# A change to a kernel

A Trainium2 kernel in raw Bass. Each change is traced through the code before it is run; then its result is given, and at the end why.

## The inputs

From the reference program:

~~~python
kernel_name = 'mk_seq_preln_d2_jaxref_r8_13ab1d'
~~~

The reference program's inputs, by name, type and shape:

~~~text
L0_attn_q: float32 [4, 256, 512]
L0_attn_w_qkv: float32 [6144, 512]
L0_attn_w_dense: float32 [512, 4096]
L0_ffn_A: float32 [64, 16, 512]
L0_ffn_B: float32 [64, 512, 16]
L0_ffn_Wr: float32 [64, 512]
L1_attn_Wq: float32 [4096, 512]
L1_attn_Wk: float32 [1024, 512]
L1_attn_Wv: float32 [1024, 512]
L1_attn_Wo: float32 [512, 4096]
L1_attn_q_norm_w: float32 [128]
L1_attn_k_norm_w: float32 [128]
L1_ffn_gate_q: int32 [1792, 512]
L1_ffn_gate_absmax: float32 [14336]
L1_ffn_up_q: int32 [1792, 512]
L1_ffn_up_absmax: float32 [14336]
L1_ffn_down_q: int32 [512, 1792]
L1_ffn_down_absmax: float32 [14336]
~~~

## The kernel

This version passes the check below. Parts that the changes do not touch are left out, as marked.

~~~python
import numpy as np
import concourse.bass as bass
from concourse import mybir
from contextlib import ExitStack
F32 = mybir.dt.float32
F32R = mybir.dt.float32r
I32 = mybir.dt.int32
ALU = mybir.AluOpType
ACT = mybir.ActivationFunctionType
AX = mybir.AxisListType
P = 128
BATCH, SEQ, D = 4, 256, 512
TOK = BATCH * SEQ
NT = TOK // P
DC = D // P
HALF = 512
GROUPS, HEADS = 8, 4
HD = 128
EXPERTS, RANK, TOPK = 64, 16, 16
ER = EXPERTS * RANK
EC = ER // P
FF = 1792
MT = FF // P
LN_EPS, RMS_EPS = 1e-5, 1e-6
MASKED = -1e30
TAKEN = -3e38
SCALE = float(np.float32(1.0) / np.sqrt(np.float32(HD)))
LORA_SCALE = 32.0 / RANK
K, Q0, Q1, Q2, Q3, V = range(6)
WT = 6
EARLY = 2 * MT
# ... lines 32 to 35 left out
def nf4_lines():
    def fused(q, scale, bias):
        return np.float32(np.float64(q) * np.float64(scale) + np.float64(bias))
    def in_two(q, scale, bias):
        return np.float32(np.float32(np.float32(q) * scale) + bias)
    def near(v, count):
        up = down = np.float32(v)
        yield up
        for _ in range(count):
            up, down = np.nextafter(up, np.float32(np.inf)), np.nextafter(down, np.float32(-np.inf))
            yield up
            yield down
    lines = []
    for sign, first in ((1, 8), (1, 10), (1, 12), (1, 14), (-1, 0), (-1, 2), (-1, 4), (-1, 6)):
        ends = [(q - 7, np.float32(sign) * NF4[q]) for q in (first, first + 1)]
        found = None
        for scale in near(ends[1][1] - ends[0][1], 60):
            for bias in near(float(ends[0][1]) - ends[0][0] * float(scale), 60):
                if all(fused(q, scale, bias) == v for q, v in ends):
                    both = all(in_two(q, scale, bias) == v for q, v in ends)
                    if found is None or both:
                        found = (float(scale), float(bias), both)
                    if both:
                        break
            if found is not None and found[2]:
                break
        lines.append(found[:2])
    return lines
def alibi_slopes():
    start = 2 ** (-2 ** (-(np.log2(GROUPS * HEADS) - 3)))
    return [float(np.float32(start * start ** i)) for i in range(GROUPS * HEADS)]
def slot_steps(b, rms, projects, first=False):
    half = 0 if b in (1, 2) else 1
    ahead = 0 if b == 0 else 1
    tiles = [K, Q0, Q1] if b in (1, 3) else [Q2, Q3, V]
    if not projects:
        tiles = []
    t = [("tile", x, half, ahead) for x in tiles]
    s = [] if first else [("pt_split",)]
    dequants = projects and not rms and not first
    if dequants:
        s += [("dq_lines", 0)]
    norms = [b - 2] if not projects and b >= 2 else []
    s += norm_begin(norms, "pool") if norms else []
    if projects or b == 1:
        s += [("scores", 0), ("mask", 0), ("max", 0, 0)] + t[0:1] + [("max", 1, 0)]
    s += [("exp", 0), ("normalise", 0)]
    s += t[1:2] + ([] if rms and not first else [("exp", 1)])
    roots = rms and b in (1, 3) and (projects or b == 1)
    if roots:
        s += [("q_rms_turn", 1 if b == 1 else 0)]
    s += [] if first else [("pv",)]
    if rms and not first:
        s += [("exp", 1)]
    if roots:
        s += [("roots", 1 if b == 1 else 0)]
    if rms and tiles and tiles[0] == K:
        s += [("k_rms", half)]
    s += t[2:3] + [("normalise", 1)]
    if dequants:
        s += [("dq_lines", 1), ("dq_top", 0)]
    ahead = not projects and b < 3
    if ahead and not roots:
        s += [("scores", 1)]
    s += [] if first else [("out", 0)]
    if ahead and not roots:
        s += [("mask", 1), ("max", 0, 1), ("max", 1, 1)]
    s += [("norm_write", batch, "act") for batch in norms]
    if tiles and tiles[-1] == V:
        s += [("v_turn", half)]
    if roots:
        s += [("k_norm", 1 if b == 1 else 0)]
    if dequants:
        s += [("dq_top", 1), ("dq_value",)]
    if not projects and rms and b in (1, 2):
        s += [("ffn_hi", k) for k in (2 * b - 2, 2 * b - 1)] + [("ffn_lo", k) for k in (2 * b - 2, 2 * b - 1)]
    s += [] if first else [("out", 1)]
    if not projects:
        s += [("scores", 1), ("mask", 1), ("max", 0, 1), ("max", 1, 1)] if ahead and roots else []
        s += [("norm_turn", batch) for batch in norms]
    if rms and tiles:
        s += [("q_rms", half, 0 if tiles[0] == K else 1)]
    if first and not rms:
        s += [("dq_first",)]
    return s + [("transpose",)]
def norm_begin(batches, who):
    s = [("norm_stats", batches), ("norm_root", batches, who)]
    return s + ([("norm_write", batches[0], "dve")] if who == "dve" else [])
def lead_steps(rms):
    if rms:
        return norm_begin([3], "dve") + [
            ("tile", K, 0, 0), ("tile", V, 0, 0), ("tile", Q0, 0, 0), ("norm_turn", 3), ("k_rms", 0),
            ("tile", Q1, 0, 0), ("v_turn", 0), ("q_rms", 0, 0), ("tile", Q2, 0, 0), ("tile", Q3, 0, 0), ("q_rms", 0, 1),
            ("tile", K, 1, 0), ("q_rms_turn", 0), ("roots", 0), ("tile", Q0, 1, 0), ("k_norm", 0), ("k_rms", 1),
            ("tile", Q1, 1, 0), ("q_rms", 1, 0)]
    s = norm_begin([0, 1], "dve") + [("norm_turn", 0), ("norm_write", 1, "dve"), ("norm_turn", 1)]
    s += norm_begin([2, 3], "dve") + [("tile", K, 0, 0), ("norm_turn", 2), ("norm_write", 3, "dve")]
    s += [("tile", Q0, 0, 0), ("norm_turn", 3)] + [("tile", x, 0, 0) for x in (Q1, Q2, Q3, V)] + [("v_turn", 0)]
    return s + [("tile", x, 1, 0) for x in (K, Q0, Q1)]
def tail_steps():
    return [("pt_split",)] + norm_begin([2], "pool") + [("pv",), ("norm_write", 2, "act"), ("out", 0), ("out", 1),
                                                        ("norm_turn", 2)]
RING_STEPS = ("tile", "k_rms", "v_turn", "q_rms", "q_rms_turn", "k_norm", "out")
NORM_STEPS = ("norm_stats", "norm_root", "norm_write", "norm_turn")
SIDE = 2
class Tally:
    def __init__(self):
        self.turns, self.n = 0, 0
    def up(self, by=1):
        self.n += by
    def value(self):
        return self.turns + self.n
class Ring(Tally):
    def __init__(self):
        super().__init__()
        self.mains, self.last = 0, [0, 0, 0]
    def take(self, side=False):
        bank = SIDE if side else self.mains % 2
        before = self.last[bank]
        self.up()
        self.mains += not side
        self.last[bank] = self.n
        return bank, before
def turn_loop(eng, count, grows, body):
    with eng.Fori(0, count) as i:
        starts = [t.n for t, _ in grows]
        for t, by in grows:
            t.turns = i * by
        body(i)
    for (t, by), n in zip(grows, starts):
        assert t.n == n + by, (t.n - n, by)
        t.turns, t.n = 0, n + by * count
        if isinstance(t, Ring):
            t.last = [v + by * (count - 1) for v in t.last]
def build(nc, x_in, w_attn, w_dense, lora_a, lora_wr, lora_b, norm_w, codes, absmax, kept, out):
    with ExitStack() as ctx:
        def sem(name):
            return ctx.enter_context(nc.semaphore(name))
        def sb(name, shape, dt=F32, scope=ctx):
            return scope.enter_context(nc.sbuf_tensor(name, shape, dt))
        def psum(name, shape):
            return ctx.enter_context(nc.psum_tensor(name, shape, F32))
        x = sb("x", [P, NT, D])
        xt_hi = sb("xt_hi", [P, DC, TOK], F32R)
        xt_lo = sb("xt_lo", [P, DC, TOK], F32R)
        ident = sb("ident", [P, P])
        xn = sb("xn", [P, 2, D])
        bn = sb("bn", [P, NT, 6])
        mv = sb("mv", [P, NT, 2])
        var_eps = sb("var_eps", [P, NT])
        rstd = sb("rstd", [P, NT])
        newton = sb("newton", [P, NT])
        shift = sb("shift", [P, NT])
        scores1 = psum("scores1", [P, HEADS, SEQ])
        scores0 = psum("scores0", [P, HEADS, P])
        turned = psum("turned", [P, 3, HEADS, P])
        ring = psum("ring", [P, 2, 512])
        s_x = [sem(f"s_x_loaded{t}") for t in range(NT)]
        s_ident = sem("s_ident")
        s_const = sem("s_const")
        s_norm_w = sem("s_norm_w")
        s_ring_full = sem("s_ring_full")
        s_ring_hi = sem("s_ring_hi")
        s_ring_free = sem("s_ring_free")
        s_xn = sem("s_xn")
        s_scores = sem("s_scores")
        s_max = sem("s_max")
        s_exp = sem("s_exp")
        s_prob = sem("s_prob")
        s_turned = sem("s_turned")
        s_pt_hi = sem("s_pt_hi")
        s_pt_lo = sem("s_pt_lo")
        s_pv = sem("s_pv")
        s_ot_hi = sem("s_ot_hi")
        s_ot_lo = sem("s_ot_lo")
        s_w_raw = [sem(f"s_w_raw{r}") for r in range(3)]
        s_wd_raw = [sem(f"s_wd_raw{r}") for r in range(2)]
        s_w = sem("s_w")
        s_wd = sem("s_wd")
        s_pool = sem("s_pool")
        s_dve = sem("s_dve")
        s_sq = sem("s_sq")
        s_sq_split = sem("s_sq_split")
        s_k_ready = sem("s_k_ready")
        s_roots = sem("s_roots")
        s_out = sem("s_out_stored")
        def mm3(o, l_hi, l_lo, r_hi, r_lo, start=True, stop=True):
            nc.tensor.matmul(o, l_lo, r_hi, start=start, stop=False)
            nc.tensor.matmul(o, l_hi, r_lo, start=False, stop=False)
            return nc.tensor.matmul(o, l_hi, r_hi, start=False, stop=stop)
        def as_f32(ap):
            return ap.bitcast(F32)
        pe_ring, act_ring, dve_ring, pool_ring = Ring(), Ring(), Ring(), Tally()
        ring_banks = [ring[:, 0, :], ring[:, 1, :], turned[:, 2, :, :].rearrange("p a b -> p (a b)")]
        act_hi, dve_hi, dve_chain, pool_chain = Tally(), Tally(), Tally(), Tally()
        act_sq, dve_sq, pool_sq, pe_sq = Tally(), Tally(), Tally(), Tally()
        pool_w, sp_w = Tally(), Tally()
        def hold(eng):
            eng.nop(nofuse=True)
        def dve_link(ins):
            ins.then_inc(s_dve, 1)
            dve_chain.up()
            nc.vector.wait_ge(s_dve, dve_chain.value())
        def pool_link(ins):
            ins.then_inc(s_pool, 1)
            pool_chain.up()
            nc.gpsimd.wait_ge(s_pool, pool_chain.value())
        def roots(eng, link, y, v, tmp):
            link(eng.tensor_scalar(y.bitcast(I32), v.bitcast(I32), -0.5, float(0x5F3759DF), ALU.mult, ALU.add))
            for _ in range(3):
                link(eng.tensor_tensor(tmp, y, y, ALU.mult))
                if eng is nc.vector:
                    link(eng.scalar_tensor_tensor(tmp, tmp, -0.5, v, ALU.mult, ALU.mult))
                    link(eng.scalar_tensor_tensor(y, tmp, 1.5, y, ALU.add, ALU.mult))
                else:
                    link(eng.tensor_tensor(tmp, tmp, v, ALU.mult))
                    link(eng.tensor_scalar(tmp, tmp, -0.5, 1.5, ALU.mult, ALU.add))
                    link(eng.tensor_tensor(y, y, tmp, ALU.mult))
        def pe_ring_bank(pe, side=False):
            bank, before = pe_ring.take(side)
            if not isinstance(pe_ring.turns, int) or before > 0:
                pe.wait_ge(s_ring_free, pe_ring.turns + before)
            return ring_banks[bank]
        def pe_ring_done(ins):
            ins.then_inc(s_ring_full, 1)
        def act_ring_tile(act, side=False):
            bank, _ = act_ring.take(side)
            act.wait_ge(s_ring_full, act_ring.value())
            return ring_banks[bank]
        def act_ring_hi(ins):
            ins.then_inc(s_ring_hi, 1)
            act_hi.up()
        def dve_ring_tile(dve, after_hi=False, side=False):
            bank, _ = dve_ring.take(side)
            if after_hi:
                dve_hi.up()
                dve.wait_ge(s_ring_hi, dve_hi.value())
            else:
                dve.wait_ge(s_ring_full, dve_ring.value())
            return ring_banks[bank]
        def dve_ring_free(ins):
            ins.then_inc(s_ring_free, 1)
        s_var = sem("s_var")
        s_shift = sem("s_shift")
        dve_normed, pe_normed, dve_vars, pool_vars, act_shifts = Tally(), Tally(), Tally(), Tally(), Tally()
        def dve_norm_stats(dve, batches):
            tiles = [t for b in batches for t in (2 * b, 2 * b + 1)]
            for t in tiles:
                if dve_normed.n < NT:
                    dve.wait_ge(s_x[t], 16)
                elif t == tiles[0]:
                    dve.wait_ge(s_ring_free, dve_ring.value())
                st = nc.vector.bn_stats(bn[:, t, :], x[:, t, :])
                dve_normed.up()
            dve_link(st)
            for t in tiles:
                st = nc.vector.bn_aggr(mv[:, t, :], bn[:, t, :])
            st.then_inc(s_var, 1)
        def norm_root(eng, link, batches):
            tiles = slice(2 * batches[0], 2 * batches[-1] + 2)
            link(eng.tensor_scalar(var_eps[:, tiles], mv[:, tiles, 1], LN_EPS, None, ALU.add))
            roots(eng, link, rstd[:, tiles], var_eps[:, tiles], newton[:, tiles])
        def dve_norm_write(b):
            for t in (2 * b, 2 * b + 1):
                nc.vector.tensor_scalar(xn[:, t % 2, :], x[:, t, :], mv[:, t, 0:1], rstd[:, t:t + 1],
                                  ALU.subtract, ALU.mult).then_inc(s_xn, 1)
        def dve_norm(dve, step):
            if step[0] == "norm_stats":
                dve_norm_stats(dve, step[1])
                dve_vars.up()
            elif step[0] == "norm_root" and step[2] == "dve":
                dve.wait_ge(s_var, dve_vars.value())
                norm_root(nc.vector, dve_link, step[1])
            elif step[0] == "norm_write" and step[2] == "dve":
                dve_norm_write(step[1])
            elif step[0] == "norm_turn":
                dve_norm_turn(dve, step[1])
        def pool_norm(pool, step):
            if step[0] == "norm_stats":
                pool_vars.up()
            elif step[0] == "norm_root" and step[2] == "pool":
                pool.wait_ge(s_var, pool_vars.value())
                norm_root(nc.gpsimd, pool_link, step[1])
                tiles = slice(2 * step[1][0], 2 * step[1][-1] + 2)
                pool_link(nc.gpsimd.tensor_tensor(shift[:, tiles], mv[:, tiles, 0], rstd[:, tiles], ALU.mult))
                nc.gpsimd.tensor_scalar(shift[:, tiles], shift[:, tiles], -1.0, 0.0, ALU.mult,
                                        ALU.add).then_inc(s_shift, 1)
            elif step[0] == "norm_turn":
                pool_ring.up(2)
        def pe_norm_turn(pe, b):
            for t in range(2 * b, 2 * b + 2):
                tile = pe_ring_bank(pe)
                pe_normed.up()
                pe.wait_ge(s_xn, pe_normed.value())
                for c in range(DC):
                    ins = nc.tensor.transpose(tile[:, c * P:(c + 1) * P], xn[:, t % 2, c * P:(c + 1) * P],
                                              ident[:, :])
                pe_ring_done(ins)
            xt_at[b] = pe_ring.n
        def act_norm(act, step):
            if step[0] == "norm_root" and step[2] == "pool":
                act_shifts.up()
            elif step[0] == "norm_write" and step[2] == "act":
                act.wait_ge(s_shift, act_shifts.value())
                act.wait_ge(s_ring_free, act_ring.value())
                for t in (2 * step[1], 2 * step[1] + 1):
                    nc.scalar.activation(xn[:, t % 2, :], x[:, t, :], ACT.Identity, bias=shift[:, t:t + 1],
                                         scale=rstd[:, t:t + 1]).then_inc(s_xn, 1)
            elif step[0] == "norm_turn":
                act_norm_turn(act, step[1])
        xt_at = [0] * BATCH
        def act_norm_turn(act, b):
            for t in range(2 * b, 2 * b + 2):
                tile = act_ring_tile(act)
                act_ring_hi(nc.scalar.copy(xt_hi[:, :, t * P:(t + 1) * P],
                                           tile.rearrange("p (c q) -> p c q", c=DC)))
        def dve_norm_turn(dve, b):
            for t in range(2 * b, 2 * b + 2):
                tile = dve_ring_tile(dve, after_hi=True)
                at = slice(t * P, (t + 1) * P)
                dve_ring_free(nc.vector.tensor_tensor(
                    xt_lo[:, :, at], tile.rearrange("p (c q) -> p c q", c=DC), as_f32(xt_hi[:, :, at]),
                    ALU.subtract))
        w_raw = sb("w_raw", [P, 3, DC * P])
        w_hi = sb("w_hi", [P, WT, DC, P], F32R)
        w_lo = sb("w_lo", [P, WT, DC, P], F32R)
        wd_raw = sb("wd_raw", [P, 2, D])
        wd_hi = sb("wd_hi", [P, HEADS, D], F32R)
        wd_lo = sb("wd_lo", [P, HEADS, D], F32R)
        tri = sb("tri", [P, P])
        pick = sb("pick", [P, 2 * P], F32R)
        rel = sb("rel", [P, SEQ + P])
# ... lines 368 to 376 left out
        def dequant_buffers(scope, name):
            lv = sb(f"lv_{name}", [P, 8, D], F32, scope)
            deq = sb(f"deq_{name}", [P, 2, D], F32, scope)
            return lv, deq
        def code_buffers(scope, name):
            code = sb(f"code_{name}", [P, 2, D], F32, scope)
            am = sb(f"absmax_{name}", [P, 2, D], F32, scope)
            return code, am
        def sp_load_codes(sp, j, par, code, am):
            sp.dma_start(code[:, par, :].bitcast(I32), codes[j, :, :]).then_inc(s_codes[par], 16)
            for side in range(2):
                sp.dma_start(am[64 * side:64 * side + 64, par, :],
                             absmax[j, side, :].partition_broadcast(64)).then_inc(s_codes[par], 16)
        def pool_centre(pool, count, par, code):
            pool.wait_ge(s_codes[par], 48 * count)
            hold(nc.gpsimd)
            nc.gpsimd.tensor_scalar(code[:, par, :], code[:, par, :].bitcast(I32), -7.0, 1.0, ALU.add,
                                    ALU.mult).then_inc(s_centred, 1)
        def act_lines(act, j, par, half, code, lv):
            if half == 0:
                act.wait_ge(s_centred, j + 1)
            for q in range(4 * half, 4 * half + 4):
                scale, offset = lines[q]
                ins = nc.scalar.activation(lv[:, q, :], code[:, par, :], ACT.Copy, bias=offset, scale=scale)
            ins.then_inc(s_lines, 1)
        def dve_top(dve, j, half, lv):
            at = 4 * half
            dve.wait_ge(s_lines, 2 * j + half + 1)
            dve_link(nc.vector.scalar_tensor_tensor(lv[:, at:at + 2, :], lv[:, at:at + 2, :], 0.0,
                                                    lv[:, at + 2:at + 4, :], ALU.max, ALU.max))
            nc.vector.tensor_tensor(lv[:, at, :], lv[:, at, :], lv[:, at + 1, :], ALU.max).then_inc(s_tops, 1)
        def pool_value(pool, j, par, lv, deq, am):
            pool.wait_ge(s_tops, 2 * j + 2)
            hold(nc.gpsimd)
            pool_link(nc.gpsimd.tensor_tensor(deq[:, par, :], lv[:, 0, :], lv[:, 4, :], ALU.subtract))
            nc.gpsimd.tensor_tensor(deq[:, par, :], deq[:, par, :], am[:, par, :], ALU.mult).then_inc(s_deq, 1)
        RING_TURN = [2 * WT + 2 + 2 * BATCH, 2 * WT + 2 + 2 * BATCH + 2 + 4 + 2 + 2]
        def split_steps(pool, dst_hi, dst_lo, src, sem_done):
            hold(nc.gpsimd)
            pool_link(nc.gpsimd.tensor_scalar(dst_hi, src, 1.0, 0.0, ALU.mult, ALU.add))
            nc.gpsimd.tensor_tensor(dst_lo, src, as_f32(dst_hi), ALU.subtract).then_inc(sem_done, 1)
        ROWS = HEADS + 1
        def attention(layer, scope):
# ... lines 420 to 430 left out
            p0 = sb(f"p0{layer}", [P, HEADS, P], F32, scope)
            p1 = sb(f"p1{layer}", [P, HEADS, SEQ], F32, scope)
            pt_hi = sb(f"pt_hi{layer}", [P, 3, HEADS, P], F32R, scope)
            pt_lo = sb(f"pt_lo{layer}", [P, 3, HEADS, P], F32R, scope)
            ot_hi = sb(f"ot_hi{layer}", [P, 2, HEADS, P], F32R, scope)
            ot_lo = sb(f"ot_lo{layer}", [P, 2, HEADS, P], F32R, scope)
            negmax = sb(f"negmax{layer}", [P, 2, HEADS], F32, scope)
            bias = sb(f"bias{layer}", [P, 2, HEADS], F32, scope)
            sums = sb(f"sums{layer}", [P, 2, HEADS], F32, scope)
            rsum = sb(f"rsum{layer}", [P, 2, HEADS], F32, scope)
# ... lines 441 to 454 left out
            def q_slot(b, k):
                return slice(b * SEQ + k * P, b * SEQ + (k + 1) * P)
# ... lines 457 to 459 left out
            def pe_steps(pe, steps, g, b):
                n = None if b is None else S0 + 4 * g + b
                pe_ring.last = [pe_ring.n] * 3
                for step in steps:
                    if step[0] == "tile":
                        _, X, half, ahead = step
                        tile = pe_ring_bank(pe)
                        if b is None and X == K:
                            pe.wait_ge(s_ring_free, xt_at[2 * half + 1])
                        if half == 0:
                            pe.wait_ge(s_w, WT * (GROUPS * layer + g + ahead) + X + 1)
# ... lines 471 to 513 left out
                    elif step[0] == "v_turn":
                        tile = pe_ring_bank(pe, side=True)
                        pe.wait_ge(s_ring_free, pe_ring.turns + v_at[0])
                        for q in range(HALF // P):
                            ins = nc.tensor.transpose(tile[:, q * P:(q + 1) * P], vt[:, q * P:(q + 1) * P],
# ... lines 519 to 538 left out
                    elif step[0] == "q_rms_turn":
# ... lines 540 to 543 left out
                        else:
                            pe.wait_ge(s_ring_free, pe_ring.value() - 1)
                        hold(nc.tensor)
                        for q in range(HALF // P):
# ... lines 548 to 560 left out
                    elif step[0] == "transpose":
# ... lines 562 to 566 left out
                        for k in range(2):
                            if k == 1:
                                pe.wait_ge(s_ring_free, pe_ring.turns + pe_ring.last[SIDE])
                            for h in range(HEADS):
                                ins = nc.tensor.transpose(turned[:, 1 + k, h, :],
# ... lines 572 to 627 left out
            def dve_steps(dve, steps, g, b):
                n = None if b is None else S0 + 4 * g + b
                for step in steps:
# ... lines 631 to 720 left out
                    elif step[0] == "roots":
                        half = step[1]
                        dve.wait_ge(s_ring_free, dve_ring.turns + dve_ms[0])
                        roots(nc.vector, dve_link, root[:, half, :, :], ms[:, :, :], ms_tmp[:, :, :])
                        dve_link(nc.vector.reciprocal(ms[:, :, :], root[:, half, :, :]))
                        group = 0 if b is None else g if half == 1 else g + 1
                        of_group = slopes[:, bass.ds(HEADS * group, HEADS)] if not isinstance(group, int) else \
                            slopes[:, HEADS * group:HEADS * group + HEADS]
                        dve_roots.up()
# ... lines 730 to 740 left out
            def pool_steps(pool, steps, g, b, refill=True, final=False):
                if b is not None:
                    squares_used[0] = pool_ring.n
                for step in steps:
# ... lines 745 to 750 left out
                    if step[0] == "tile":
                        _, X, half, ahead = step
                        if rms and X != V:
                            pool_sq.up()
                            part = half if X == K else (half + 1 + X - Q0) % 2
                            pool.wait_ge(s_sq, pool_sq.value())
                            if squares_used[0]:
# ... lines 758 to 762 left out
                    elif step[0] == "k_norm":
                        cols = slice(step[1] * HALF, (step[1] + 1) * HALF)
                        keys = k_raw[:, step[1], :]
                        pool.wait_ge(s_ring_free, pool_ring.value())
                        hold(nc.gpsimd)
                        nc.gpsimd.tensor_scalar(kt_f[:, 2 * step[1]:2 * step[1] + 2, :],
                                                keys.rearrange("p (b s) -> p b s", b=2)[:, :, 0:P],
                                                1.0, 0.0, ALU.mult, ALU.add)
                        split_steps(pool, kt_hi[:, cols], kt_lo[:, cols], keys, s_k_ready)
                    elif step == ("out", 1) and b == 0 and g is not GROUPS:
                        pool.wait_ge(s_ring_full, pool_ring.value())
                        pool_split_wd(pool)
                    elif step[0] == "dq_first":
                        pool_centre(pool, 1, 0, code)
                    elif step[0] == "dq_value":
                        pool.wait_ge(s_kept, 16 * (4 * g + b - 1) + 16)
                        pool_value(pool, 4 * g + b - 1, (b - 1) % 2, lv, deq, am)
                        if not (final and b == 0):
                            pool_centre(pool, 2 * g + b // 2 + 1, b % 2, code)
                    elif step[0] == "ffn_lo":
                        ffn_lo(pool, step[1])
            def sp_keep(sp, g, b, final):
                j, par = 4 * g + b - 1, (b - 1) % 2
                sp.wait_ge(s_deq, j + 1)
                sp.dma_start(kept[j, :, :], deq[:, par, :]).then_inc(s_kept, 16)
                if not (final and b in (0, 3)):
                    sp_load_codes(sp, j + 2, par, code, am)
            def sp_steps(sp, steps, g, b, refill=True, final=False):
                for step in steps:
                    if step[0] == "tile" and step[2] == 1 and refill:
                        sp_load_w(sp, step[1], GROUPS * layer + g + step[3] + 1)
                    elif step == ("out", 1) and b == 0 and g is not GROUPS:
                        sp_load_wd(sp, GROUPS * layer + g)
                        if not rms:
                            sp_keep(sp, g, b, final)
                    elif step[0] == "dq_first":
                        for j in range(2):
                            sp_load_codes(sp, j, j, code, am)
                    elif step[0] == "dq_value" and b != 0:
                        sp_keep(sp, g, b, final)
            def walk(eng, do, grows, pool_like=False):
                do(eng, lead_steps(rms), 0, None)
                do(eng, slot_steps(0, rms, True, first=True), 0, 0)
                last = GROUPS - 1
                def turn(g, **more):
                    for b in (1, 2, 3):
                        do(eng, slot_steps(b, rms, True), g, b, **more)
                    do(eng, slot_steps(0, rms, True), g + 1, 0, **more)
                if pool_like:
                    turn_loop(eng, last - 1, grows, turn)
                    turn(last - 1, refill=not rms, final=True)
                else:
                    turn_loop(eng, last, grows, turn)
                if do is pe_steps:
                    last_slots[layer] = pe_ring.n
                for b in (1, 2, 3):
                    do(eng, slot_steps(b, rms, False), last, b)
                do(eng, tail_steps(), GROUPS, 0)
            hi_turn = 2 * (WT - 1 - rms) + 2
            def pe(eng):
                walk(eng, pe_steps, [(pe_ring, ring_turn), (pe_sq, 10 * rms), (pe_roots, 2 * rms)])
            def act(eng):
                walk(eng, act_steps, [(act_ring, ring_turn), (act_hi, hi_turn),
                                      (act_sq, 10 * rms)])
            def dve(eng):
                walk(eng, dve_steps, [(dve_ring, ring_turn), (dve_hi, hi_turn),
                                      (dve_chain, 4 * (3 + 2) + (22 if rms else 4 * 2)),
                                      (dve_sq, 10 * rms), (dve_roots, 2 * rms)])
            def pool(eng):
                if layer == 0:
                    nc.gpsimd.memset(deq[:, :, :], 0.0).then_inc(s_kept, 32)
                    for X in range(WT):
                        pool_split_w(eng, X)
                else:
                    eng.wait_ge(s_ring_full, attention_starts[1])
                pool_split_wd(eng)
                walk(eng, pool_steps, [(pool_ring, ring_turn), (pool_chain, WT + HEADS + (12 if rms else 4)),
                                       (pool_sq, 10 * rms), (pool_w, 2), (pool_wd, 2)], True)
            def sp(eng):
                if layer == 0:
                    for X in range(WT):
                        sp_load_w(eng, X, 0)
                sp_load_wd(eng, GROUPS * layer)
                walk(eng, sp_steps, [(sp_w, WT), (sp_wd, HEADS)], True)
            return pe, act, dve, pool, sp
        pool_wd, sp_wd = Tally(), Tally()
        def pool_split_w(pool, X):
            if X % 3 == 0:
                pool_w.up()
            pool.wait_ge(s_w_raw[X % 3], 16 * pool_w.value())
            split_steps(pool, w_hi[:, X, :, :], w_lo[:, X, :, :],
                        w_raw[:, X % 3, :].rearrange("p (c d) -> p c d", c=DC), s_w)
        def pool_split_wd(pool):
            for h in range(HEADS):
                if h % 2 == 0:
                    pool_wd.up()
                pool.wait_ge(s_wd_raw[h % 2], 16 * pool_wd.value())
                split_steps(pool, wd_hi[:, h, :], wd_lo[:, h, :], wd_raw[:, h % 2, :], s_wd)
        def sp_load_w(sp, X, group):
            if not (isinstance(sp_w.turns, int) and sp_w.n < 3):
                sp.wait_ge(s_w, sp_w.value() - 2)
            sp_w.up()
            sp.dma_start(w_raw[:, X % 3, :], w_attn[group, X, :, :]).then_inc(s_w_raw[X % 3], 16)
        def sp_load_wd(sp, group):
            for h in range(HEADS):
                if not (isinstance(sp_wd.turns, int) and sp_wd.n < 2):
                    sp.wait_ge(s_wd, sp_wd.value() - 1)
                sp_wd.up()
                sp.dma_start(wd_raw[:, h % 2, :], w_dense[group, h, :, :]).then_inc(s_wd_raw[h % 2], 16)
# ... lines 872 to 888 left out
        AW = EXPERTS + ER
        UNITS = ER // 256
        def expert_steps():
# ... lines 892 to 894 left out
            s = [("split_a", 0)] + head(0) + [("split_a", p) for p in range(1, UNITS + 1)] + [("router", 0)]
            s += norm_begin([3], "pool") + ranks(0)[0:2] + [("norm_write", 3, "act")] + ranks(0)[2:4] + head(1)
            s += [("norm_turn", 3)]
            s += gated(0) + [("router", 1)] + [("split_b", p) for p in range(UNITS)] + ranks(1) + [("out", 0)]
            s += head(2) + gated(1) + [("router", 2)] + norm_begin([0], "pool") + ranks(2)
            s += [("norm_write", 0, "act"), ("out", 1), ("norm_turn", 0)] + head(3) + gated(2)
            s += [("router", 3)] + norm_begin([1], "pool") + ranks(3)
# ... lines 902 to 904 left out
        def experts(scope):
# ... lines 906 to 929 left out
            def piece(step):
                p = step[1]
                if step[0] == "split_b":
                    at = slice(2 * p, 2 * p + 2)
                    return b_raw[:, at, :], b_hi[:, at, :], b_lo[:, at, :], s_lora_raw[1], UNITS + 1 + p + 1
                at = slice(EXPERTS + 256 * (p - 1), EXPERTS + 256 * p) if p else slice(0, EXPERTS)
                return a_raw[:, :, at], a_hi[:, :, at], a_lo[:, :, at], s_lora_raw[0], p + 1
            def sp(eng):
                eng.wait_ge(s_ring_full, last_slots[0])
                eng.wait_ge(s_kept, 16 * EARLY + 32)
                eng.dma_start(a_raw[:, :, 0:EXPERTS], lora_wr).then_inc(s_lora_raw[0], 16)
                eng.dma_start(a_raw[:, :, EXPERTS:AW], lora_a).then_inc(s_lora_raw[0], 16)
                eng.wait_ge(s_split, UNITS + 1)
                eng.dma_start(b_raw, lora_b).then_inc(s_lora_raw[1], 16)
            def pe(eng):
                scores_at = 0
                for step in expert_steps():
                    b = step[1]
                    if step[0] == "scores":
                        tokens = slice(b * SEQ, (b + 1) * SEQ)
                        tile = pe_ring_bank(eng)
                        if b == 0:
                            eng.wait_ge(s_split, 1)
                        eng.wait_ge(s_ring_free, xt_at[b])
                        for c in range(DC):
                            ins = mm3(tile[0:EXPERTS, 0:SEQ], a_hi[:, c, 0:EXPERTS], a_lo[:, c, 0:EXPERTS],
# ... lines 956 to 958 left out
                    elif step[0] == "turn_scores":
                        eng.wait_ge(s_ring_free, scores_at)
                        if b:
                            eng.wait_ge(s_top, b)
# ... lines 963 to 1016 left out
            def act(eng):
                out_at = 0
                for step in expert_steps():
                    b = step[1]
                    if step[0] in ("split_a", "split_b"):
                        raw, hi, _, landed, count = piece(step)
                        if count == 1:
                            eng.wait_ge(s_ring_free, attention_tiles[0])
                        eng.wait_ge(landed, 32 if landed is s_lora_raw[0] else 16)
                        nc.scalar.copy(hi, raw).then_inc(s_split_hi, 1)
                    elif step[0] == "scores":
# ... lines 1028 to 1064 left out
            def pool(eng):
                eng.wait_ge(s_ring_free, attention_tiles[0])
                ones = ranks[0:EXPERTS, EC // 2:EC, :].rearrange("p c d -> p (c d)")
                pool_link(nc.gpsimd.memset(ones, 1.0))
# ... lines 1069 to 1116 left out
            def router(eng, b):
# ... lines 1118 to 1121 left out
                dve_link(ins)
                nc.vector.tensor_scalar(top_neg[:, :], top[:, :, 0, 0], -1.0, None, ALU.mult).then_inc(s_top, 1)
                for k in range(2):
                    for t in range(2):
# ... lines 1126 to 1142 left out
        TILES = 6
        LAST = MT // 2 - 1
# ... lines 1145 to 1157 left out
        def ffn_source(k):
            return ffn_in["stage"][:, k, :] if k < 4 else ffn_in["deq"][:, k - 4, :]
        def ffn_hi(act, k, i=0):
            if k < 4:
                act.wait_ge(s_staged[k], 16 * (i + 1))
            else:
                act.wait_ge(s_deq, EARLY + 2 * i + k - 4 + 1)
            nc.scalar.copy(wq_hi[:, k, :], ffn_source(k)).then_inc(s_wq_hi, 1)
        def ffn_lo(pool, k, i=0):
            pool.wait_ge(s_wq_hi, TILES * i + k + 1)
            hold(nc.gpsimd)
            nc.gpsimd.tensor_tensor(wq_lo[:, k, :], ffn_source(k), as_f32(wq_hi[:, k, :]),
                                    ALU.subtract).then_inc(s_wq, 1)
        def nf4(scope):
# ... lines 1172 to 1184 left out
            def tops(par, ahead):
                return [("top", par, 0, ahead), ("top", par, 1, ahead), ("value", par, ahead)]
            def splits(ahead, *tiles):
                return [("hi", k, ahead) for k in tiles] + [("lo", k, ahead) for k in tiles]
            opening = [("centre", 0, 0), ("centre", 1, 0), ("unit", 0), ("lines", 0, 0, 0), ("lines", 0, 1, 0)]
# ... lines 1190 to 1210 left out
            def walk(eng, do, grows=()):
                do(eng, opening, 0)
                turn_loop(eng, LAST - 1, grows, lambda i: do(eng, middle, i + 1))
                do(eng, closing, LAST)
            def above(eng, s, v, low=1):
                if not isinstance(v, int) or v >= low:
                    eng.wait_ge(s, v)
            def sp(eng):
                def load_codes(n, par):
                    sp_load_codes(eng, EARLY + n, par, code, am)
                def load_stage(i, k):
                    eng.dma_start(stage[:, k, :], kept[4 * i + k, :, :]).then_inc(s_staged[k], 16)
                def refill(eng, i, more=True):
                    for par in range(2):
                        n = 2 * (i + 1) + par
                        if more:
                            eng.wait_ge(s_deq, EARLY + n + 1)
                            load_codes(n + 2, par)
                    for k in range(4):
                        if more:
                            eng.wait_ge(s_wq, TILES * (i + 1) + k + 1)
                            load_stage(i + 2, k)
# ... lines 1233 to 1244 left out
            def slot_used(eng, i, k, ahead):
                if k in (0, 1):
                    eng.wait_ge(s_gu, 2 * (4 * i + 2) + 2)
                elif k in (2, 3):
                    eng.wait_ge(s_gu, 2 * (4 * i + 3) + 2)
                else:
                    above(eng, s_dn, NT * (i + ahead))
            def act(eng):
                def do(eng, steps, i):
                    for step in steps:
                        if step[0] == "silu":
                            u = 4 * i + step[1]
                            eng.wait_ge(s_gu, 2 * u + 1)
                            above(eng, s_h, u - 1)
                            nc.scalar.activation(sg[:, step[1] % 2, :], gu[step[1] % 2][0],
                                                 ACT.Silu).then_inc(s_silu, 1)
                        elif step[0] == "h_hi":
                            u = 4 * i + step[1]
                            eng.wait_ge(s_h, u + 1)
                            mm, half = step[1] % 2, step[1] // 2
                            nc.scalar.copy(h_hi[:, mm, half * HALF:(half + 1) * HALF],
                                           hf[:, step[1] % 2, :]).then_inc(s_h_hi, 1)
                        elif step[0] == "lines":
                            _, par, half, ahead = step
                            eng.wait_ge(s_deq, EARLY + 2 * (i + ahead) + par)
                            act_lines(eng, EARLY + 2 * (i + ahead) + par, par, half, code, lv)
                        elif step[0] in NORM_STEPS:
                            act_norm(eng, step)
                        elif step[0] == "hi":
                            slot_used(eng, i, step[1], step[2])
                            ffn_hi(eng, step[1], i + step[2])
# ... lines 1276 to 1278 left out
                def do(eng, steps, i):
                    for step in steps:
                        if step[0] in NORM_STEPS:
                            pool_norm(eng, step)
                        elif step[0] == "centre":
                            _, par, ahead = step
                            pool_centre(eng, EARLY // 2 + i + ahead + 1, par, code)
                        elif step[0] == "value":
                            _, par, ahead = step
                            above(eng, s_wq, TILES * (i + ahead - 1) + 4 + par + 1)
                            pool_value(eng, EARLY + 2 * (i + ahead) + par, par, lv, deq, am)
                        elif step[0] == "lo":
                            ffn_lo(eng, step[1], i + step[2])
                walk(eng, do, [(pool_chain, 2)])
            def dve(eng):
                def do(eng, steps, i):
                    for step in steps:
                        if step[0] in NORM_STEPS:
                            dve_norm(eng, step)
                        elif step[0] == "h":
                            u = 4 * i + step[1]
                            eng.wait_ge(s_silu, u + 1)
                            eng.wait_ge(s_gu, 2 * u + 2)
                            nc.vector.tensor_tensor(hf[:, step[1] % 2, :], sg[:, step[1] % 2, :],
                                                    gu[step[1] % 2][1], ALU.mult).then_inc(s_h, 1)
                        elif step[0] == "h_lo":
                            u = 4 * i + step[1]
                            mm, half = step[1] % 2, step[1] // 2
                            cols = slice(half * HALF, (half + 1) * HALF)
                            eng.wait_ge(s_h_hi, u + 1)
                            nc.vector.tensor_tensor(h_lo[:, mm, cols], hf[:, step[1] % 2, :],
                                                    as_f32(h_hi[:, mm, cols]), ALU.subtract).then_inc(s_h_lo, 1)
                        elif step[0] == "top":
                            _, par, half, ahead = step
                            dve_top(eng, EARLY + 2 * (i + ahead) + par, half, lv)
                        elif step[0] == "add":
                            for t in range(4 * step[1], 4 * step[1] + 4):
                                eng.wait_ge(s_dn, NT * i + t + 1)
                                nc.vector.tensor_tensor(x[:, t, :], x[:, t, :], dn[t % 4], ALU.add).then_inc(s_added, 1)
                walk(eng, do, [(dve_chain, 4)])
            def pe(eng):
                def do(eng, steps, i):
                    for step in steps:
                        if step[0] == "unit":
                            k = step[1]
                            u, mm, half = 4 * i + k, k % 2, k // 2
                            cols = slice(half * HALF, (half + 1) * HALF)
                            if isinstance(i, int) and i == 0 and mm == 0:
                                eng.wait_ge(s_ring_free, xt_at[2 * half + 1])
                            above(eng, s_h, u - 1)
                            for kind in range(2):
                                w = 2 * mm + kind
                                if half == 0:
                                    eng.wait_ge(s_wq, TILES * i + w + 1)
                                for c in range(DC):
                                    at = slice(c * P, (c + 1) * P)
                                    ins = mm3(gu[k % 2][kind], wq_hi[:, w, at], wq_lo[:, w, at], xt_hi[:, c, cols],
                                              xt_lo[:, c, cols], start=c == 0, stop=c == DC - 1)
                                ins.then_inc(s_gu, 1)
                        elif step[0] == "down":
                            eng.wait_ge(s_h_lo, 4 * i + 2 * step[1] + 2)
                            if step[1] == 0:
                                eng.wait_ge(s_wq, TILES * i + TILES)
                            for t in range(4 * step[1], 4 * step[1] + 4):
                                above(eng, s_added, NT * i + t - 3)
                                for mm in range(2):
                                    at = slice(t * P, (t + 1) * P)
                                    ins = mm3(dn[t % 4], h_hi[:, mm, at], h_lo[:, mm, at], wq_hi[:, 4 + mm, :],
                                              wq_lo[:, 4 + mm, :], start=mm == 0, stop=mm == 1)
                                ins.then_inc(s_dn, 1)
                        elif step[0] == "norm_turn":
                            pe_norm_turn(eng, step[1])
# ... lines 1351 to 1366 left out
        def _(pe):
            pe.wait_ge(s_ident, 2)
            pe_a(pe)
            attention_tiles[0] = pe_ring.n
            pe_b(pe)
            attention_starts[1] = pe_ring.n
            pe.wait_ge(s_const, 1)
            pe_c(pe)
            attention_tiles[1] = pe_ring.n
            pe_d(pe)
        @block.scalar
        def _(act):
            act_a(act)
            act_b(act)
            act_c(act)
            act_d(act)
        @block.vector
        def _(dve):
            dve.wait_ge(s_ident, 2)
            dve_a(dve)
            dve_b(dve)
            dve.wait_ge(s_norm_w, 32)
            dve_link(nc.vector.tensor_scalar(norm_cols[:, 2:3], norm_cols[:, 0:1], norm_cols[:, 1:2], SCALE,
                                             ALU.mult, ALU.mult))
            dve.wait_ge(s_const, 2)
            dve_c(dve)
            dve_d(dve)
# ... lines 1394 to 1422 left out
        def _(sp):
            for t in range(NT):
                sp.dma_start(x[:, t, :], x_in[t * P:(t + 1) * P, :]).then_inc(s_x[t], 16)
            for i in range(2):
                sp.dma_start(norm_cols[:, i:i + 1], norm_w[i, :].rearrange("(p a) -> p a", a=1)).then_inc(s_norm_w, 16)
            sp_a(sp)
            sp_b(sp)
            sp_c(sp)
            sp_d(sp)
def kernel(L0_attn_q, L0_attn_w_qkv, L0_attn_w_dense, L0_ffn_A, L0_ffn_B, L0_ffn_Wr, L1_attn_Wq, L1_attn_Wk,
# ... lines 1433 to 1436 left out
    def attn_tiles(wq, wk, wv):
        q = np.asarray(wq).reshape(GROUPS, HEADS, HD, DC, P)
        k = np.asarray(wk).reshape(GROUPS, 1, HD, DC, P)
        v = np.asarray(wv).reshape(GROUPS, 1, HD, DC, P)
        tiles = np.concatenate([k, q, v], axis=1)
        return tiles.transpose(0, 1, 4, 3, 2).reshape(GROUPS, WT, P, DC * HD)
    def by_chunk(w):
        return np.asarray(w).T.reshape(DC, P, -1).transpose(1, 0, 2)
    def hidden_in(q):
        return np.asarray(q).reshape(MT, P, DC, P).transpose(0, 3, 2, 1).reshape(MT, P, D)
    def hidden_in_absmax(a):
        return np.asarray(a).reshape(MT, P, DC, 2).transpose(0, 3, 2, 1).reshape(MT, 2, D)
    def by_hidden(gate, up):
        return np.stack([gate, up], axis=1).reshape(EARLY, *gate.shape[1:])
# ... lines 1451 to 1469 left out
    args = {n[:-5]: nc.dram_tensor(n, a.shape, mybir.dt.from_np(a.dtype), kind="ExternalInput").ap()
            for n, a in arrays.items()}
    out = nc.dram_tensor("out_dram", (TOK, D), F32, kind="ExternalOutput").ap()
    kept = nc.dram_tensor("kept_dram", (EARLY, P, D), F32, kind="Internal").ap()
# ... lines 1474 to 1477 left out
~~~

## The check

Each version is built for the chip and then run in the instruction-level simulator with its race detector on. The run must end, and the outputs must be finite and agree with the reference within bounds. A version can fail by a data race, a semaphore race, a deadlock, NaN or inf, wrong values, a read of memory that it has not written, or a refusal by the build. The simulator fills memory that was never written with NaN and refuses most reads of bytes that still belong to an earlier tile.

## Change 1, to the kernel above

~~~diff
--- before.py
+++ after.py
@@ -120,6 +120,8 @@
     return s + [("transpose",)]
 def norm_begin(batches, who):
     s = [("norm_stats", batches), ("norm_root", batches, who)]
+    if who == "first":
+        return s + [("norm_write", batches[0], "dve"), ("norm_write", batches[1], "act")]
     return s + ([("norm_write", batches[0], "dve")] if who == "dve" else [])
 def lead_steps(rms):
     if rms:
@@ -128,9 +130,9 @@
             ("tile", Q1, 0, 0), ("v_turn", 0), ("q_rms", 0, 0), ("tile", Q2, 0, 0), ("tile", Q3, 0, 0), ("q_rms", 0, 1),
             ("tile", K, 1, 0), ("q_rms_turn", 0), ("roots", 0), ("tile", Q0, 1, 0), ("k_norm", 0), ("k_rms", 1),
             ("tile", Q1, 1, 0), ("q_rms", 1, 0)]
-    s = norm_begin([0, 1], "dve") + [("norm_turn", 0), ("norm_write", 1, "dve"), ("norm_turn", 1)]
-    s += norm_begin([2, 3], "dve") + [("tile", K, 0, 0), ("norm_turn", 2), ("norm_write", 3, "dve")]
-    s += [("tile", Q0, 0, 0), ("norm_turn", 3)] + [("tile", x, 0, 0) for x in (Q1, Q2, Q3, V)] + [("v_turn", 0)]
+    s = norm_begin([0, 1], "first") + [("norm_turn", 0), ("norm_turn", 1)] + norm_begin([2, 3], "first")
+    s += [("tile", K, 0, 0), ("tile", Q0, 0, 0), ("norm_turn", 2), ("tile", Q1, 0, 0), ("norm_turn", 3)]
+    s += [("tile", x, 0, 0) for x in (Q2, Q3, V)] + [("v_turn", 0)]
     return s + [("tile", x, 1, 0) for x in (K, Q0, Q1)]
 def tail_steps():
     return [("pt_split",)] + norm_begin([2], "pool") + [("pv",), ("norm_write", 2, "act"), ("out", 0), ("out", 1),
@@ -198,6 +200,7 @@
         s_ring_hi = sem("s_ring_hi")
         s_ring_free = sem("s_ring_free")
         s_xn = sem("s_xn")
+        s_xn_early = sem("s_xn_early")
         s_scores = sem("s_scores")
         s_max = sem("s_max")
         s_exp = sem("s_exp")
@@ -295,17 +298,24 @@
             tiles = slice(2 * batches[0], 2 * batches[-1] + 2)
             link(eng.tensor_scalar(var_eps[:, tiles], mv[:, tiles, 1], LN_EPS, None, ALU.add))
             roots(eng, link, rstd[:, tiles], var_eps[:, tiles], newton[:, tiles])
+        xn_early = [None]
+        def xn_of(t):
+            return xn_early[0][:, t % 2, :] if xn_early[0] is not None and t % 4 >= 2 else xn[:, t % 2, :]
         def dve_norm_write(b):
             for t in (2 * b, 2 * b + 1):
-                nc.vector.tensor_scalar(xn[:, t % 2, :], x[:, t, :], mv[:, t, 0:1], rstd[:, t:t + 1],
+                nc.vector.tensor_scalar(xn_of(t), x[:, t, :], mv[:, t, 0:1], rstd[:, t:t + 1],
                                   ALU.subtract, ALU.mult).then_inc(s_xn, 1)
         def dve_norm(dve, step):
             if step[0] == "norm_stats":
                 dve_norm_stats(dve, step[1])
                 dve_vars.up()
-            elif step[0] == "norm_root" and step[2] == "dve":
+            elif step[0] == "norm_root" and step[2] in ("dve", "first"):
                 dve.wait_ge(s_var, dve_vars.value())
                 norm_root(nc.vector, dve_link, step[1])
+                if step[2] == "first":
+                    tiles = slice(2 * step[1][0], 2 * step[1][-1] + 2)
+                    nc.vector.scalar_tensor_tensor(shift[:, tiles], mv[:, tiles, 0], -1.0, rstd[:, tiles], ALU.mult,
+                                                   ALU.mult).then_inc(s_shift, 1)
             elif step[0] == "norm_write" and step[2] == "dve":
                 dve_norm_write(step[1])
             elif step[0] == "norm_turn":
@@ -325,22 +335,27 @@
         def pe_norm_turn(pe, b):
             for t in range(2 * b, 2 * b + 2):
                 tile = pe_ring_bank(pe)
-                pe_normed.up()
-                pe.wait_ge(s_xn, pe_normed.value())
+                if xn_early[0] is not None and t % 4 >= 2:
+                    pe.wait_ge(s_xn_early, t // 4 * 2 + t % 2 + 1)
+                else:
+                    pe_normed.up()
+                    pe.wait_ge(s_xn, pe_normed.value())
                 for c in range(DC):
-                    ins = nc.tensor.transpose(tile[:, c * P:(c + 1) * P], xn[:, t % 2, c * P:(c + 1) * P],
+                    ins = nc.tensor.transpose(tile[:, c * P:(c + 1) * P], xn_of(t)[:, c * P:(c + 1) * P],
                                               ident[:, :])
                 pe_ring_done(ins)
             xt_at[b] = pe_ring.n
         def act_norm(act, step):
-            if step[0] == "norm_root" and step[2] == "pool":
+            if step[0] == "norm_root" and step[2] in ("pool", "first"):
                 act_shifts.up()
             elif step[0] == "norm_write" and step[2] == "act":
                 act.wait_ge(s_shift, act_shifts.value())
-                act.wait_ge(s_ring_free, act_ring.value())
+                if act_ring.n > 0:
+                    act.wait_ge(s_ring_free, act_ring.value())
                 for t in (2 * step[1], 2 * step[1] + 1):
-                    nc.scalar.activation(xn[:, t % 2, :], x[:, t, :], ACT.Identity, bias=shift[:, t:t + 1],
-                                         scale=rstd[:, t:t + 1]).then_inc(s_xn, 1)
+                    nc.scalar.activation(xn_of(t), x[:, t, :], ACT.Identity, bias=shift[:, t:t + 1],
+                                         scale=rstd[:, t:t + 1]).then_inc(
+                                             s_xn if xn_early[0] is None else s_xn_early, 1)
             elif step[0] == "norm_turn":
                 act_norm_turn(act, step[1])
         xt_at = [0] * BATCH
@@ -801,7 +816,10 @@
                     elif step[0] == "dq_value" and b != 0:
                         sp_keep(sp, g, b, final)
             def walk(eng, do, grows, pool_like=False):
+                xn_early[0] = None if rms else p1[:, :, :].rearrange("p h k -> p (h k)").rearrange(
+                    "p (t d) -> p t d", d=D)
                 do(eng, lead_steps(rms), 0, None)
+                xn_early[0] = None
                 do(eng, slot_steps(0, rms, True, first=True), 0, 0)
                 last = GROUPS - 1
                 def turn(g, **more):
~~~

### Trace

1. Hunks in order.
 - `norm_begin`: for `who == "first"` it appends a "dve" write of the first batch and an "act" write of the second.
 - `lead_steps(False)`: both halves use "first". New order: turn 0, turn 1, norm of [2, 3], K, Q0, turn 2, Q1, turn 3, Q2, Q3, V, v_turn.
 - New semaphore `s_xn_early`.
 - `xn_early`, `xn_of(t)`: tiles with `t % 4 >= 2` (2, 3, 6, 7) go to another buffer. `dve_norm_write` uses it.
 - `dve_norm`: "first" takes the root on VectorE and writes `shift`, incrementing `s_shift`.
 - `pe_norm_turn`: early tiles wait on `s_xn_early`, the others on `s_xn`.
 - `act_norm`: "first" raises `act_shifts`, the ring wait is guarded by `act_ring.n > 0`, and the destination and semaphore are chosen.
 - `walk`: `xn_early[0]` is a view of `p1` during the lead when `not rms`, then None.

2. Is the view legal? `p1` is `[P, HEADS, SEQ]` = [128, 4, 256] F32, 1024 elements per partition. It flattens and splits with d=512 into [128, 2, 512], the shape of `xn`. The buffer is contiguous SBUF, readable by TensorE and writable by ScalarE, and `xn_of(t)[:, c * P:(c + 1) * P]` is a 128-column slice of it. Nothing is allocated, so no space sum is needed.

3. Does each engine see the same setting? `xn_early[0]` is set inside `walk`, around each engine's own `do(eng, lead_steps(rms), 0, None)`. For the non-rms layer PE, ACT and DVE all trace the lead with the view and the rest with None. For rms it is None, and "dve" writes batch 3 to `xn` with `s_xn` as before. The choices agree.

4. New VectorE instruction: `scalar_tensor_tensor(shift[:, tiles], mv[:, tiles, 0], -1.0, rstd[:, tiles], mult, mult)`. Tiles 0:4, then 4:8; all operands are [128, 4] fp32 in SBUF starting at partition 0. It gives -mean*rstd. A same-engine read-after-write needs a wait on VectorE. The last write of `rstd` is linked: `dve_link` waits on `s_dve` after it. `mv` was covered by `dve.wait_ge(s_var, dve_vars.value())`. The next neighbour, `dve_norm_write`, does not read `shift`. Both inputs are ready. It is not linked, so `dve_chain` does not move, and it sits outside the counted loop.

5. ACT's first write, batch 1. `act_shifts` is 1, so the wait is `s_shift >= 1`, and `act_ring.n` is 0, so no ring wait. Does ACT read `x` tiles 2 and 3 before they land? DVE waited `s_x[t] >= 16` for t = 0..3 before `bn_stats`, and the shift increment follows through linked waits. `rstd` is complete too. `p1` in this first layer has no earlier printed user. The missing ring wait guards nothing, since no tile has been turned. ACT writes slots 0 and 1 of the view; `s_xn_early` becomes 1, 2. The arithmetic is `rstd*x + shift` = (x-mean)*rstd, the layer norm.

6. PE counts. Batch 0: `s_xn >= 1, 2` from DVE. Batch 1: t=2 gives 0*2+0+1 = 1, t=3 gives 2. Batch 2: `pe_normed` 3, 4 from DVE's write of batch 2. Batch 3: t=6 gives 2+0+1 = 3, t=7 gives 4, ACT's third and fourth increments. After the lead `s_xn` is 4 and `pe_normed.n` is 4, so the next norm waits for 5 and gets the fifth increment. `dve_normed` still reaches 8 through the stats, so the `< NT` test keeps its meaning.

7. Reuse of `xn` by batch 2 on DVE. DVE's queue holds norm_turn 0 and 1 first, each `dve.wait_ge(s_ring_hi, ...)` up to 4. ACT raises that after `s_ring_full` 4, which PE raised on the last transpose of tile 3. PE's reads of `xn` for tiles 0 and 1 are therefore finished.

8. Reuse of `p1` by batch 3 on ACT. `act_ring.n` is 4, so it waits `s_ring_free >= 4` and `s_shift >= 2`. Free 4 comes from DVE's `xt_lo` of tile 3, behind PE's transposes of tiles 2 and 3. That closes the write-after-read.

9. Can the first slot overwrite `p1` while PE still transposes tiles 6 and 7? The step ("exp", 1) comes after the lead on every engine. ACT's norm_turn 3 waits for `s_ring_full` of both tiles and DVE's waits for `s_ring_hi`, so either possible writer is behind the transposes. The exp body is left out, but any writer on ACT or DVE has this order.

10. Ring order and `xt_at`. Entries: turns 1..4, K 5, Q0 6, turn 2 7..8, Q1 9, turn 3 10..11, Q2 12, Q3 13, V 14, v_turn 15 on the side, then K, Q0, Q1 as 16..18. All engines follow one list, so banks alternate alike. K half 0 waits for `xt_at[1]` = 4, which covers tokens 0..511. K half 1 waits for `xt_at[3]` = 11, which covers all eight tiles. Q1 half 0 reads only tokens 0..511, so standing before turn 3 does not matter. The total of 18 is unchanged, and V and v_turn keep their numbers for `v_at`.

11. Deadlock? ACT blocks at write 3 until DVE has done turn 1, the stats and the root. DVE needs for that only `s_ring_hi` 1..4 and `s_x` 4..7. ACT issued those four copies earlier. PE may fill K and Q0 (5, 6) meanwhile, then waits for free 5 at entry 7; ACT and DVE reach tile K after their norm work. PE's wait `s_xn >= 3` is met by DVE's write of batch 2, placed before K. No cycle appears.

12. Two engines now increment `s_shift`: DVE twice, Pool later. Can Pool's first one satisfy ACT's wait for 1 or 2? `pool_norm` acts only on "pool", after `s_var >= 3`. DVE raises that in the last-group slots, after its `s_ring_free` wait, far past both ACT waits. `act_shifts` then reads 3 = 2 + 1. Pool's rewrite of `shift` and `rstd` is ordered by the same path behind ACT's lead reads. `s_xn_early` has one incrementer and one waiter.

13. Left out: most of `act_steps` and `dve_steps`, including their norm dispatch. Layer 0's later slots already use ("norm_write", b, "act"), so dispatch of that tuple exists. Whether an unseen setup line touches `p1` cannot be judged. One semaphore more stays below the 256 on the core, of which some are reserved, on the printed list.

14. Weighing: the riskiest new access is ACT's write of tiles 6 and 7 into `p1` while PE could still read tiles 2 and 3. It is closed by `act.wait_ge(s_ring_free, act_ring.value())` at 4. Counts, buffers and order agree, so the version is expected to pass; the residual risk lies in the unseen bodies.

Verdict before the run: it passes the check (chance of passing: 90 in 100).

### Result

The version passed the check. It also gave the right result on a Trainium2 chip.

## Why change 1 passed

A near version failed with a semaphore race:

~~~text
SemaphoreRace: PE (I-54) waits for semaphore $114 s_xn >= 1, which can be met by DVE (I-5103) (incremented it to 1) and also by Activation (I-3789) (incremented it to 3), Activation (I-3790) (incremented it to 4): on hardware the wait may pass after either.
~~~

From that version to this one:

~~~diff
--- before.py
+++ after.py
@@ -201,4 +201,5 @@
         s_ring_free = sem("s_ring_free")
         s_xn = sem("s_xn")
+        s_xn_early = sem("s_xn_early")
         s_scores = sem("s_scores")
         s_max = sem("s_max")
@@ -335,6 +336,9 @@
             for t in range(2 * b, 2 * b + 2):
                 tile = pe_ring_bank(pe)
-                pe_normed.up()
-                pe.wait_ge(s_xn, pe_normed.value())
+                if xn_early[0] is not None and t % 4 >= 2:
+                    pe.wait_ge(s_xn_early, t // 4 * 2 + t % 2 + 1)
+                else:
+                    pe_normed.up()
+                    pe.wait_ge(s_xn, pe_normed.value())
                 for c in range(DC):
                     ins = nc.tensor.transpose(tile[:, c * P:(c + 1) * P], xn_of(t)[:, c * P:(c + 1) * P],
@@ -351,5 +355,6 @@
                 for t in (2 * step[1], 2 * step[1] + 1):
                     nc.scalar.activation(xn_of(t), x[:, t, :], ACT.Identity, bias=shift[:, t:t + 1],
-                                         scale=rstd[:, t:t + 1]).then_inc(s_xn, 1)
+                                         scale=rstd[:, t:t + 1]).then_inc(
+                                             s_xn if xn_early[0] is None else s_xn_early, 1)
             elif step[0] == "norm_turn":
                 act_norm_turn(act, step[1])
~~~

The easiest place to break is the first pair of writes. After the shared root, VectorE writes tiles 0 and 1 to `xn` while ScalarE writes tiles 2 and 3 to the `p1` view. ScalarE waits only on `s_shift` there, which VectorE raises before its writes, so nothing orders the two engines' completions.

In the near version both incremented `s_xn`. The message says PE's wait for `s_xn >= 1` "can be met by DVE" and also by the Activation increments, which that run counted as 3 and 4. On a chip, a ScalarE increment arriving first would let PE transpose `xn` tile 0 before its write (not run).

The passing version sends ScalarE's lead increments to `s_xn_early`, and PE waits `pe.wait_ge(s_xn_early, t // 4 * 2 + t % 2 + 1)`, giving 1, 2, 3, 4. Lead waits on `s_xn` are 1 to 4, from VectorE alone. The deciding rule comes from the message: a count must not be reachable by another engine's increment that is ordered neither after the wait nor after the increments the wait counts. In the kernel before the change VectorE made all the lead writes. ScalarE's later `s_xn` increments stand behind `act.wait_ge(s_ring_free, act_ring.value())`, so they follow the lead.

The trace in hindsight. Step 6 decided it: it pairs each PE wait with one engine's increments, batches 0 and 2 on `s_xn`, 1 and 3 on `s_xn_early`. It gives the counts but never asks what sharing one semaphore would do; step 12 asks that only of `s_shift`.

Step 11 is false in "needs for that only `s_ring_hi` 1..4 and `s_x` 4..7": VectorE also waits for `s_var` at 2 and for `s_dve`. Both are its own increments, so no cycle follows.

Step 9 guesses at "either possible writer", as the exp bodies are left out; step 13 leaves open an unseen touch of `p1`. The passes in the simulator and on the chip show no harm from either in those runs. Recounted, entries 1 to 18, `xt_at[1]` = 4 and `xt_at[3]` = 11 hold.

To carry over. When a change moves some of a buffer's writes to a second engine with no order between the two, check whether both increment one semaphore, and whether each consumer wait can be met by the engine that did not write its tile.
